# A change to a kernel

A Trainium2 kernel in raw Bass. Each change is traced through the code before it is run; then its result is given, and at the end why.

## The inputs

From the reference program:

~~~python
kernel_name = 'mk_conv_seq_d1_conv_nchw512_r2_c1aab3'
_drawn_inputs = setup_inputs
def setup_inputs(seed: int=0):
    np.random.seed(seed)
    _w = jnp.asarray
    def _rec_inputs():
        import jax
        import jax.numpy as jnp
        _gk = jax.random.key(seed)
        x = 7.22e-05 + 1 * jax.random.normal(jax.random.fold_in(_gk, 1), (4, 256, 32, 32), jnp.float32)
        return x
    x = _rec_inputs()
    def _L0_conv_setup():
        import jax, jax.numpy as jnp
        import numpy as np
        C = 256
        CQK = C // 8
        key = jax.random.key(seed)
        ks = jax.random.split(key, 7)
        s = 0.02
        x = jax.random.normal(ks[0], (4, C, 32, 32), dtype=jnp.float32)
        Wq = jax.random.normal(ks[1], (CQK, C), dtype=jnp.float32) * s
        bq = jnp.zeros((CQK,), dtype=jnp.float32)
        Wk = jax.random.normal(ks[2], (CQK, C), dtype=jnp.float32) * s
        bk = jnp.zeros((CQK,), dtype=jnp.float32)
        Wv = jax.random.normal(ks[3], (C, C), dtype=jnp.float32) * s
        bv = jnp.zeros((C,), dtype=jnp.float32)
        return {'x': x, 'Wq': Wq, 'bq': bq, 'Wk': Wk, 'bk': bk, 'Wv': Wv, 'bv': bv}
    _L0_conv_all = _L0_conv_setup()
    _L0_conv_in = {k: v for k, v in _L0_conv_all.items() if k in ('Wq', 'bq', 'Wk', 'bk', 'Wv', 'bv')}
    del _L0_conv_all
    return {'x': x, 'L0_conv_Wq': _L0_conv_in['Wq'], 'L0_conv_bq': _L0_conv_in['bq'], 'L0_conv_Wk': _L0_conv_in['Wk'], 'L0_conv_bk': _L0_conv_in['bk'], 'L0_conv_Wv': _L0_conv_in['Wv'], 'L0_conv_bv': _L0_conv_in['bv']}
def setup_inputs(seed=0):
    import zlib
    import numpy as np
    out = dict(_drawn_inputs(seed))
    spreads = {'L0_conv_bq': (0.0, 0.8), 'L0_conv_bk': (0.0, 0.8), 'L0_conv_bv': (0.0, 0.1)}
    factors = {'L0_conv_Wq': 4.268, 'L0_conv_Wk': 4.042, 'L0_conv_Wv': 3.241}
    for name, (base, spread) in spreads.items():
        noise = np.random.default_rng([zlib.crc32(name.encode()), seed]).standard_normal(out[name].shape)
        drawn = base * np.exp(spread * noise) if base else spread * noise
        out[name] = jnp.asarray(drawn.astype(out[name].dtype))
    for name, factor in factors.items():
        out[name] = (out[name] * factor).astype(out[name].dtype)
    return out
~~~

## The kernel

This version passes the check below.

~~~python
from contextlib import ExitStack
import concourse.bass as bass
from concourse import mybir
def nonlocal_attention(nc, x, wqk_t, bias_qk, wv_t, bv, out):
    fp32 = mybir.dt.float32
    fp32r = mybir.dt.float32r
    ALU = mybir.AluOpType
    ACT = mybir.ActivationFunctionType
    AX = mybir.AxisListType
    P = 128
    BATCH, C, N = x.shape
    CQK = C // 8
    CT = C // P
    HALF = N // 2
    QUARTER = N // 4
    JT = N // P
    TH = JT // 2
    VT = HALF // C
    PER = 2 * JT
    TILES = BATCH * PER
    RING = 8
    AHEAD = 2
    SHIFT = 3 * CQK
    K_A = SHIFT
    K_B = SHIFT + 2
    DMA = 16
    HI, LO = 0, 1
    def cut_by_act(n):
        return n % PER in ((0, 1, 9, 11) if n < PER else (0, 9, 11))
    def split_by_pool(n):
        return n % PER in (0, 9, 11, 13)
    S, QK, V, ROW = "scores", "project q, k", "project v", "shifts to rows"
    FRONT = {0: (S, 6, 0), 1: (S, 7, 0), 2: (QK, 0, 1), 3: (QK, 1, 1),
             7: (S, 0, 1), 8: (S, 1, 1), 9: (S, 2, 1), 10: (S, 3, 1), 11: (V, 0, 1),
             12: (S, 4, 1), 14: (S, 5, 1), 15: (V, 1, 1)}
    SLOT = {item[:2]: n % 2 for n, item in enumerate(FRONT.values())}
    FIRST_FRONT = FRONT | {0: (S, 5, 0), 1: (S, 6, 0), 2: (S, 7, 0), 3: (QK, 0, 1), 4: (QK, 1, 1)}
    ROWS = {5: (ROW, 1, 0), 13: (ROW, 0, 1)}
    CUT_X = (5, 6, 7, 8)
    SPLIT_X = 12
    x_v = x.rearrange("b (t p) n -> b p t n", p=P)
    out_v = out.rearrange("b (t p) n -> b p t n", p=P)
    ctx = ExitStack()
    with ctx:
        def sb(name, shape, dt=fp32):
            return ctx.enter_context(nc.sbuf_tensor(name, shape, dt))
        def sem(name):
            return ctx.enter_context(nc.semaphore(name))
        x_sb = sb("x_sb", [P, BATCH, CT, N])
        x_hi = sb("x_hi", [P, 2, CT, N], fp32r)
        x_lo = sb("x_lo", [P, 2, CT, N], fp32r)
        wqk = sb("wqk", [P, CT, P])
        wqk_hi = sb("wqk_hi", [P, CT, P], fp32r)
        wqk_lo = sb("wqk_lo", [P, CT, P], fp32r)
        wqk_pair = sb("wqk_pair", [P, CT, P], fp32r)
        qk_rest = sb("qk_rest", [P, N])
        wv = sb("wv", [P, CT, C])
        wv_hi = sb("wv_hi", [P, CT, C], fp32r)
        wv_lo = sb("wv_lo", [P, CT, C], fp32r)
        bias = sb("bias", [P, 2])
        idle = sb("idle", [P, HALF], mybir.dt.bfloat16)
        bv_sb = sb("bv_sb", [P, CT])
        eye = sb("eye", [P, P])
        eye_r = sb("eye_r", [P, P], fp32r)
        qk_parts = sb("qk_parts", [P, N], fp32r)
        q_a = sb("q_a", [P, N], fp32r)
        k_a = sb("k_a", [P, N], fp32r)
        q_b = sb("q_b", [P, N], fp32r)
        k_b = sb("k_b", [P, N], fp32r)
        v_hi = sb("v_hi", [P, JT, C], fp32r)
        v_lo = sb("v_lo", [P, JT, C], fp32r)
        dump = sb("dump", [P, 2, N])
        negmax = sb("negmax", [P, JT])
        rowsum = sb("rowsum", [P, JT])
        logsum = sb("logsum", [P, JT])
        shift = sb("shift", [P, JT])
        shift_parts = sb("shift_parts", [P, JT, 2], fp32r)
        w_full = sb("w_full", [P, RING, HALF])
        w_hi = sb("w_hi", [P, RING, HALF], fp32r)
        w_lo = sb("w_lo", [P, RING, HALF], fp32r)
        o_sb = sb("o_sb", [P, 2, CT, HALF])
        acc = ctx.enter_context(nc.psum_tensor("acc", [P, CT, HALF], fp32))
        st = ctx.enter_context(nc.psum_tensor("st", [P, 2, HALF], fp32))
        slot = [ctx.enter_context(nc.psum_tensor(f"slot{i}", [P, N], fp32)) for i in range(2)]
        x0_in = [sem(f"x0_in{i}") for i in range(3)]
        x1_in = sem("x1_in")
        x_in = sem("x_in")
        wqk_in = sem("wqk_in")
        wv_in = sem("wv_in")
        bias_in = sem("bias_in")
        bv_in = sem("bv_in")
        idle_made = sem("idle_made")
        eye_made = sem("eye_made")
        eye_cut = sem("eye_cut")
        ones_put = sem("ones_put")
        wqk_cut = sem("wqk_cut")
        wqk_split = sem("wqk_split")
        pair_made = sem("pair_made")
        wv_cut = sem("wv_cut")
        wv_split = sem("wv_split")
        x0_cut = sem("x0_cut")
        x0_split = sem("x0_split")
        x1_cut = sem("x1_cut")
        x1_split = sem("x1_split")
        x_cut = sem("x_cut")
        x_split = sem("x_split")
        k_hi_put = sem("k_hi_put")
        k_lo_put = sem("k_lo_put")
        q_hi_put = sem("q_hi_put")
        q_lo_put = sem("q_lo_put")
        q_dup_put = sem("q_dup_put")
        qk_ready = sem("qk_ready")
        qk_cut_done = sem("qk_cut_done")
        qk_rested = sem("qk_rested")
        qk_split = sem("qk_split")
        qa_in = [sem("qa_in0"), sem("qa_in1")]
        ka_in = [sem("ka_in0"), sem("ka_in1")]
        qb_in = [sem("qb_in0"), sem("qb_in1")]
        q_dup_in = [sem("q_dup_in0"), sem("q_dup_in1")]
        k_dup_in = [sem("k_dup_in0"), sem("k_dup_in1")]
        kb_in = [sem("kb_in0"), sem("kb_in1")]
        scores_ready = sem("scores_ready")
        negmax_ready = sem("negmax_ready")
        rowsum_ready = sem("rowsum_ready")
        logsum_ready = sem("logsum_ready")
        shift_full = sem("shift_full")
        shift_cut = sem("shift_cut")
        shift_ready = sem("shift_ready")
        row_ready = sem("row_ready")
        row_put = sem("row_put")
        v_ready = sem("v_ready")
        v_cut = sem("v_cut")
        v_cut_dve = sem("v_cut_dve")
        v_split = sem("v_split")
        st_ready = sem("st_ready")
        exp_done = sem("exp_done")
        w_cut_act = sem("w_cut_act")
        w_cut_dve = sem("w_cut_dve")
        w_split_pool = sem("w_split_pool")
        w_split_dve = sem("w_split_dve")
        av_done = sem("av_done")
        acc0_ready = sem("acc0_ready")
        acc_read = sem("acc_read")
        out_sent = [sem("out_sent0"), sem("out_sent1")]
        def cols(h):
            return slice(h * HALF, (h + 1) * HALF)
        def quarter(i):
            return slice(i * QUARTER, (i + 1) * QUARTER)
        def piece(i):
            return i // 2, cols(i % 2)
        def front(b, s):
            what, k, image = ((FRONT if b else FIRST_FRONT) | ROWS).get(s, (None, 0, 0))
            return (what, k, image) if b + image < BATCH else (None, 0, 0)
        def flat(banks):
            return banks[:, :, :].rearrange("p i n -> p (i n)")
        FIRST_HOME = {0: flat(acc), 1: flat(st), 2: slot[0][:, :], 3: flat(acc),
                      4: slot[1][:, :], 5: slot[0][:, :], 6: slot[1][:, :], 7: slot[0][:, :]}
        FIRST_V = (slot[1][:, cols(1)], st[:, 1, :], slot[0][:, cols(0)], slot[0][:, cols(1)])
        def s_home(b, t):
            return FIRST_HOME[t] if b == 0 else slot[SLOT[S, t]][:, :]
        def v_home(b, i):
            return FIRST_V[i] if b == 0 else slot[SLOT[V, i // 2]][:, cols(i % 2)]
        def qk_home(b, h):
            return slot[1 - SLOT[QK, h] if b == 1 else SLOT[QK, h]][:, 0:HALF]
        def blocks(engine, dst, row, src_row, h, done):
            engine.dma_start(dst[row * CQK:(row + 1) * CQK, cols(h)].bitcast(fp32),
                             qk_parts[src_row * CQK:(src_row + 1) * CQK, cols(h)].bitcast(fp32)).then_inc(done, DMA)
        CUT_COUNT, SPLIT_COUNT = [], []
        for n in range(TILES):
            CUT_COUNT.append(sum(cut_by_act(m) == cut_by_act(n) for m in range(n + 1)))
            SPLIT_COUNT.append(sum(split_by_pool(m) == split_by_pool(n) for m in range(n + 1)))
        def wait_w_cut(engine, n):
            engine.wait_ge(w_cut_act if cut_by_act(n) else w_cut_dve, CUT_COUNT[n])
        def wait_w_split(engine, n):
            engine.wait_ge(w_split_pool if split_by_pool(n) else w_split_dve, SPLIT_COUNT[n])
        def wait_ring(engine, n):
            if n >= RING:
                engine.wait_ge(av_done, n - RING + 1)
        block = ctx.enter_context(nc.Block())
        @block.sync
        def _(sp):
            sp.dma_start(x_sb[:, 0, 0, :], x_v[0, :, 0, :]).then_inc(x0_in[0], DMA)
            for h in range(2):
                sp.dma_start(x_sb[:, 0, 1, cols(h)], x_v[0, :, 1, cols(h)]).then_inc(x0_in[1 + h], DMA)
            sp.dma_start(wv[:, :, :], wv_t.rearrange("(t p) m -> p t m", p=P)).then_inc(wv_in, DMA)
            sp.dma_start(x_sb[:, 1, :, :], x_v[1]).then_inc(x1_in, DMA)
            def first_stacks(b):
                sp.wait_ge(scores_ready, JT * b)
                for h in range(2):
                    sp.wait_ge(kb_in[h], DMA * b)
                    sp.wait_ge(qb_in[h], DMA * b)
                for h in range(2):
                    sp.wait_ge(qk_cut_done, 2 * (b - 1) + h + 1)
                    blocks(sp, k_a, 0, 0, h, ka_in[h])
                    blocks(sp, q_a, 0, 1, h, qa_in[h])
                for h in range(2):
                    sp.wait_ge(qk_split, 2 * (b - 1) + h + 1)
                    blocks(sp, k_a, 1, 2, h, ka_in[h])
                    blocks(sp, q_a, 2, 3, h, qa_in[h])
            def second_stack(dst, src, h, done):
                sp.dma_start(dst[0:SHIFT, cols(h)].bitcast(fp32), src[0:SHIFT, cols(h)].bitcast(fp32)).then_inc(done, DMA)
            for h in range(2):
                sp.wait_ge(k_lo_put, h + 1)
                sp.wait_ge(k_hi_put, h + 1)
                second_stack(k_b, k_a, h, kb_in[h])
                sp.wait_ge(q_lo_put, h + 2)
                sp.wait_ge(q_dup_put, h + 1)
                second_stack(q_b, q_a, h, qb_in[h])
            for b in range(2, BATCH):
                sp.dma_start(x_sb[:, b, :, :], x_v[b]).then_inc(x_in, DMA)
                sp.wait_ge(x_in, DMA * (b - 1))
            def send(b, h):
                sp.wait_ge(acc_read, 2 * (2 * b + h) + 2)
                sp.dma_start(out_v[b, :, :, cols(h)], o_sb[:, h, :, :]).then_inc(out_sent[h], DMA)
            for b in range(BATCH - 1):
                first_stacks(b + 1)
                sp.wait_ge(st_ready, PER * b + JT)
                sp.wait_ge(qa_in[0], 2 * DMA * (b + 1))
                sp.wait_ge(q_dup_in[0], DMA * (b + 1))
                second_stack(q_b, q_a, 0, qb_in[0])
                send(b, 0)
                sp.wait_ge(st_ready, PER * b + JT + TH)
                sp.wait_ge(ka_in[0], 2 * DMA * (b + 1))
                sp.wait_ge(k_dup_in[0], DMA * (b + 1))
                second_stack(k_b, k_a, 0, kb_in[0])
                sp.wait_ge(st_ready, PER * b + PER)
                sp.wait_ge(ka_in[1], 2 * DMA * (b + 1))
                sp.wait_ge(k_dup_in[1], DMA * (b + 1))
                second_stack(k_b, k_a, 1, kb_in[1])
                sp.wait_ge(qa_in[1], 2 * DMA * (b + 1))
                sp.wait_ge(q_dup_in[1], DMA * (b + 1))
                second_stack(q_b, q_a, 1, qb_in[1])
                send(b, 1)
            send(BATCH - 1, 0)
            for c in range(CT):
                sp.wait_ge(acc_read, 4 * BATCH - 1 + c)
                sp.dma_start(out_v[BATCH - 1, :, c, cols(1)], o_sb[:, 1, c, :]).then_inc(out_sent[1], DMA)
            for h in range(2):
                sp.wait_ge(out_sent[h], DMA * (BATCH + h))
        @block.gpsimd
        def _(pool):
            nc.gpsimd.memset(eye[:, :], 0.0).then_inc(eye_made, 1)
            pool.wait_ge(eye_made, 1)
            nc.gpsimd.affine_select(out=eye[:, :], in_=eye[:, :], compare_op=ALU.not_equal, fill=1.0,
                                    base=0, pattern=[[-1, P]], channel_multiplier=1).then_inc(eye_made, 1)
            pool.wait_ge(eye_made, 2)
            nc.gpsimd.tensor_copy(eye_r[:, :], eye[:, :]).then_inc(eye_cut, 1)
            pool.wait_ge(eye_cut, 1)
            nc.gpsimd.memset(k_b[SHIFT:K_B, :].bitcast(fp32), 1.0).then_inc(ones_put, 1)
            pool.wait_ge(ones_put, 1)
            pool.dma_start(bv_sb[:, :], bv).then_inc(bv_in, DMA)
            def put_q_dup(h):
                pool.wait_ge(q_hi_put, h + 1)
                nc.gpsimd.tensor_copy(q_a[0:CQK, cols(h)],
                                      q_a[2 * CQK:3 * CQK, cols(h)].bitcast(fp32)).then_inc(q_dup_put, 1)
            def second_blocks(b, h):
                pool.wait_ge(scores_ready, JT * b)
                pool.wait_ge(kb_in[h], DMA * b)
                pool.wait_ge(qb_in[h], DMA * b)
                pool.wait_ge(qk_cut_done, 2 * (b - 1) + h + 1)
                blocks(pool, k_a, 2, 0, h, k_dup_in[h])
                blocks(pool, q_a, 1, 1, h, q_dup_in[h])
            def split_w(n):
                if not split_by_pool(n):
                    return
                pool.wait_ge(exp_done, n + 1)
                wait_w_cut(pool, n)
                wait_ring(pool, n)
                r = n % RING
                nc.gpsimd.tensor_tensor(w_lo[:, r, :], w_full[:, r, :],
                                        w_hi[:, r, :].bitcast(fp32), ALU.subtract).then_inc(w_split_pool, 1)
            def prepare_x1(i):
                if i == 0:
                    pool.wait_ge(x1_in, DMA)
                nc.gpsimd.tensor_copy(x_hi[:, 1, :, quarter(i)], x_sb[:, 1, :, quarter(i)]).then_inc(x1_cut, 1)
                pool.wait_ge(x1_cut, i + 1)
                nc.gpsimd.tensor_tensor(x_lo[:, 1, :, quarter(i)], x_sb[:, 1, :, quarter(i)],
                                        x_hi[:, 1, :, quarter(i)].bitcast(fp32), ALU.subtract).then_inc(x1_split, 1)
            for half, (parts, made) in enumerate(((wqk_hi, wqk_cut), (wqk_lo, wqk_split))):
                pool.wait_ge(made, 1)
                nc.gpsimd.tensor_copy(
                    wqk_pair[:, :, half * 2 * CQK:(half + 1) * 2 * CQK].rearrange("p c (g r) -> p c g r", g=2),
                    parts[:, :, :].bitcast(fp32).rearrange("p c (g d r) -> p c g d r", g=2, d=2)[:, :, :, 0, :],
                ).then_inc(pair_made, 1)
            pool.wait_ge(pair_made, 2)
            pool.wait_ge(x0_split, 4)
            pool.wait_ge(wv_in, DMA)
            nc.gpsimd.tensor_copy(wv_hi[:, :, :], wv[:, :, :]).then_inc(wv_cut, 1)
            pool.wait_ge(wv_cut, 1)
            nc.gpsimd.tensor_tensor(wv_lo[:, :, :], wv[:, :, :], wv_hi[:, :, :].bitcast(fp32),
                                    ALU.subtract).then_inc(wv_split, 1)
            pool.wait_ge(wv_split, 1)
            put_q_dup(0)
            pool.wait_ge(q_dup_put, 1)
            prepare_x1(0)
            pool.wait_ge(x1_split, 1)
            put_q_dup(1)
            pool.wait_ge(q_dup_put, 2)
            for i in range(1, 3):
                prepare_x1(i)
            pool.wait_ge(shift_ready, 1)
            prepare_x1(3)
            for n in range(TILES):
                if n % PER == JT and n // PER + 1 < BATCH:
                    for h in range(2):
                        second_blocks(n // PER + 1, h)
                split_w(n)
        @block.scalar
        def _(act):
            act.dma_start(wqk[:, :, :], wqk_t.rearrange("(t p) m -> p t m", p=P)).then_inc(wqk_in, DMA)
            act.dma_start(bias[:, :], bias_qk).then_inc(bias_in, DMA)
            act.preload_act_table_set("natural_log_exp_and_others")
            for i in range(4):
                c, part = piece(i)
                act.wait_ge(x0_in[max(0, i - 1)], DMA)
                nc.scalar.activation(x_hi[:, 0, c, part], x_sb[:, 0, c, part], ACT.Copy).then_inc(x0_cut, 1)
            def cut_qk(b, h):
                act.wait_ge(qk_ready, 2 * b + h + 1)
                act.wait_ge(qb_in[h], DMA * b)
                act.wait_ge(kb_in[h], DMA * b)
                nc.scalar.activation(qk_parts[0:2 * CQK, cols(h)], qk_home(b, h)[0:2 * CQK, :],
                                     ACT.Identity, bias=bias[0:2 * CQK, 1:2]).then_inc(qk_cut_done, 1)
            def sum_exp(b, t):
                act.wait_ge(negmax_ready, JT * b + t + 1)
                if b == 0 and t in (2, 3):
                    act.wait_ge(rowsum_ready, t - 1)
                nc.scalar.activation(dump[:, t % 2, :], s_home(b, t), ACT.Exp,
                                     bias=negmax[:, t:t + 1], accum_out=rowsum[:, t:t + 1]).then_inc(rowsum_ready, 1)
            def log_sums(b, h):
                act.wait_ge(rowsum_ready, JT * b + TH * h + TH)
                nc.scalar.activation(logsum[:, TH * h:TH * h + TH], rowsum[:, TH * h:TH * h + TH],
                                     ACT.Ln).then_inc(logsum_ready, 1)
            def put_rows(b, h):
                act.wait_ge(row_ready, 2 * b + h + 1)
                nc.scalar.activation(q_b[SHIFT:K_B, cols(h)], st[0:2, 0, :], ACT.Copy).then_inc(row_put, 1)
            def first_cut_v(i):
                act.wait_ge(v_ready, i + 1)
                nc.scalar.activation(v_hi[:, VT * i:VT * i + VT, :],
                                     v_home(0, i).rearrange("p (j c) -> p j c", c=C), ACT.Copy).then_inc(v_cut, 1)
            def cut_v(b, i):
                act.wait_ge(v_ready, 4 * b + i + 1)
                act.wait_ge(av_done, PER * (b - 1) + JT + VT * i + VT)
                nc.scalar.activation(v_hi[:, VT * i:VT * i + VT, :],
                                     v_home(b, i).rearrange("p (j c) -> p j c", c=C), ACT.Copy).then_inc(v_cut, 1)
            def exp(n):
                r, j = n % RING, n % JT
                act.wait_ge(st_ready, n + 1)
                if cut_by_act(n):
                    wait_ring(act, n)
                    nc.scalar.activation(w_hi[:, r, :], st[:, j % 2, :], ACT.Exp).then_inc(w_cut_act, 1)
                if n >= RING:
                    wait_w_split(act, n - RING)
                nc.scalar.activation(w_full[:, r, :], st[:, j % 2, :], ACT.Exp).then_inc(exp_done, 1)
            def cut_x(b, i):
                if i == 0:
                    act.wait_ge(x_in, DMA * (b - 1))
                    act.wait_ge(v_ready, 4 * (b - 1))
                nc.scalar.activation(x_hi[:, b % 2, :, quarter(i)], x_sb[:, b, :, quarter(i)],
                                     ACT.Copy).then_inc(x_cut, 1)
            def put_k_hi(h):
                act.wait_ge(qk_ready, h + 1)
                nc.scalar.activation(k_a[0:2 * CQK, cols(h)], qk_home(0, h)[0:2 * CQK, :],
                                     ACT.Identity, bias=bias[0:2 * CQK, 0:1]).then_inc(k_hi_put, 1)
            def put_q_hi(h):
                nc.scalar.activation(q_a[2 * CQK:3 * CQK, cols(h)], qk_home(0, h)[2 * CQK:3 * CQK, :],
                                     ACT.Identity, bias=bias[2 * CQK:3 * CQK, 0:1]).then_inc(q_hi_put, 1)
            act.wait_ge(bias_in, DMA)
            put_k_hi(0)
            put_k_hi(1)
            put_q_hi(0)
            put_q_hi(1)
            for t in range(TH):
                sum_exp(0, t)
            log_sums(0, 0)
            first_cut_v(1)
            put_rows(0, 0)
            first_cut_v(2)
            exp(0)
            first_cut_v(3)
            exp(1)
            def turn(b):
                for s in range(PER):
                    if PER * b + s + AHEAD < TILES:
                        exp(PER * b + s + AHEAD)
                    if b == 0 and s == 0:
                        sum_exp(0, TH)
                    what, k, image = front(b, s)
                    if what == ROW:
                        put_rows(b + image, k)
                    if s in CUT_X and b + 2 < BATCH:
                        cut_x(b + 2, CUT_X.index(s))
                    what, t, image = front(b, s - 1)
                    if what == S:
                        sum_exp(b + image, t)
                        if t % TH == TH - 1:
                            log_sums(b + image, t // TH)
                    what, k, image = front(b, s)
                    if what == QK:
                        cut_qk(b + 1, k)
                    if what == V:
                        for i in (2 * k, 2 * k + 1):
                            cut_v(b + 1, i)
            for b in range(BATCH):
                turn(b)
        @block.vector
        def _(dve):
            nc.vector.memset(idle[:, :], 0.0).then_inc(idle_made, 1)
            dve.wait_ge(wqk_in, DMA)
            nc.vector.tensor_copy(wqk_hi[:, :, :], wqk[:, :, :]).then_inc(wqk_cut, 1)
            dve.wait_ge(wqk_cut, 1)
            nc.vector.tensor_tensor(wqk_lo[:, :, :], wqk[:, :, :], wqk_hi[:, :, :].bitcast(fp32),
                                    ALU.subtract).then_inc(wqk_split, 1)
            for i in range(4):
                c, part = piece(i)
                dve.wait_ge(x0_cut, i + 1)
                nc.vector.tensor_tensor(x_lo[:, 0, c, part], x_sb[:, 0, c, part],
                                        x_hi[:, 0, c, part].bitcast(fp32), ALU.subtract).then_inc(x0_split, 1)
            def split_x(b, i):
                dve.wait_ge(x_cut, 4 * (b - 2) + i + 1)
                nc.vector.tensor_tensor(x_lo[:, b % 2, :, quarter(i)], x_sb[:, b, :, quarter(i)],
                                        x_hi[:, b % 2, :, quarter(i)].bitcast(fp32), ALU.subtract).then_inc(x_split, 1)
            def put_k_lo(h):
                dve.wait_ge(k_hi_put, h + 1)
                nc.vector.scalar_tensor_tensor(
                    out=k_a[2 * CQK:3 * CQK, cols(h)], in0=qk_home(0, h)[0:CQK, :], scalar=bias[0:CQK, 0:1],
                    in1=k_a[0:CQK, cols(h)].bitcast(fp32), op0=ALU.add, op1=ALU.subtract).then_inc(k_lo_put, 1)
            def put_q_lo(part):
                h = part.start // HALF
                rows = slice(2 * CQK, 3 * CQK)
                dve.wait_ge(q_hi_put, h + 1)
                nc.vector.scalar_tensor_tensor(
                    out=q_a[CQK:2 * CQK, part], in0=qk_home(0, h)[rows, part.start - h * HALF:part.stop - h * HALF],
                    scalar=bias[rows, 0:1], in1=q_a[rows, part].bitcast(fp32),
                    op0=ALU.add, op1=ALU.subtract).then_inc(q_lo_put, 1)
            def split_qk(b, h):
                dve.wait_ge(qk_cut_done, 2 * (b - 1) + h + 1)
                nc.vector.scalar_tensor_tensor(
                    out=qk_rest[2 * CQK:P, cols(h)], in0=qk_home(b, h)[0:2 * CQK, :],
                    scalar=bias[0:2 * CQK, 1:2], in1=qk_parts[0:2 * CQK, cols(h)].bitcast(fp32),
                    op0=ALU.add, op1=ALU.subtract).then_inc(qk_rested, 1)
            def add_rest(b, h):
                dve.wait_ge(qk_rested, 2 * (b - 1) + h + 1)
                nc.vector.tensor_tensor(qk_parts[2 * CQK:P, cols(h)], qk_home(b, h)[2 * CQK:P, :],
                                        qk_rest[2 * CQK:P, cols(h)], ALU.add).then_inc(qk_split, 1)
            def row_max(b, t):
                dve.wait_ge(scores_ready, JT * b + t + 1)
                nc.vector.tensor_reduce(out=negmax[:, t:t + 1], in_=s_home(b, t),
                                        op=ALU.max, axis=AX.X, negate=True).then_inc(negmax_ready, 1)
            def shifts(b, h):
                part = slice(TH * h, TH * h + TH)
                dve.wait_ge(logsum_ready, 2 * b + h + 1)
                nc.vector.tensor_tensor(shift[:, part], negmax[:, part], logsum[:, part],
                                        ALU.subtract).then_inc(shift_full, 1)
                dve.wait_ge(shift_full, 2 * b + h + 1)
                nc.vector.tensor_copy(shift_parts[:, part, HI], shift[:, part]).then_inc(shift_cut, 1)
                dve.wait_ge(shift_cut, 2 * b + h + 1)
                nc.vector.tensor_tensor(shift_parts[:, part, LO], shift[:, part],
                                        shift_parts[:, part, HI].bitcast(fp32), ALU.subtract).then_inc(shift_ready, 1)
            def first_cut_v():
                dve.wait_ge(v_ready, 1)
                nc.vector.tensor_copy(v_hi[:, 0:VT, :],
                                      v_home(0, 0).rearrange("p (j c) -> p j c", c=C)).then_inc(v_cut_dve, 1)
            def split_v(b, i):
                if b == 0 and i == 0:
                    dve.wait_ge(v_cut_dve, 1)
                else:
                    dve.wait_ge(v_cut, 4 * b + i)
                nc.vector.tensor_tensor(v_lo[:, VT * i:VT * i + VT, :],
                                        v_home(b, i).rearrange("p (j c) -> p j c", c=C),
                                        v_hi[:, VT * i:VT * i + VT, :].bitcast(fp32), ALU.subtract).then_inc(v_split, 1)
            def cut_w(n):
                if cut_by_act(n):
                    return
                r = n % RING
                dve.wait_ge(exp_done, n + 1)
                wait_ring(dve, n)
                nc.vector.tensor_copy(w_hi[:, r, :], w_full[:, r, :]).then_inc(w_cut_dve, 1)
            def split_w(n):
                if split_by_pool(n):
                    return
                r = n % RING
                dve.wait_ge(exp_done, n + 1)
                wait_w_cut(dve, n)
                wait_ring(dve, n)
                nc.vector.tensor_tensor(w_lo[:, r, :], w_full[:, r, :],
                                        w_hi[:, r, :].bitcast(fp32), ALU.subtract).then_inc(w_split_dve, 1)
            def finish(b, h, c):
                if c == 0:
                    dve.wait_ge(acc0_ready, 2 * b + h + 1)
                    if b:
                        dve.wait_ge(out_sent[h], DMA * b)
                else:
                    dve.wait_ge(av_done, PER * b + JT * h + JT)
                nc.vector.scalar_tensor_tensor(out=o_sb[:, h, c, :], in0=acc[:, c, :], scalar=bv_sb[:, c:c + 1],
                                               in1=x_sb[:, b, c, cols(h)], op0=ALU.add, op1=ALU.add).then_inc(acc_read, 1)
            dve.wait_ge(bias_in, DMA)
            put_k_lo(0)
            put_k_lo(1)
            put_q_lo(slice(0, P))
            put_q_lo(slice(P, HALF))
            for t in range(TH):
                row_max(0, t)
            put_q_lo(cols(1))
            first_cut_v()
            shifts(0, 0)
            split_v(0, 0)
            split_v(0, 1)
            split_v(0, 2)
            row_max(0, TH)
            split_v(0, 3)
            for n in range(AHEAD):
                cut_w(n)
                split_w(n)
            dve.wait_ge(bv_in, DMA)
            def turn(b):
                for s in range(PER):
                    n = PER * b + s + AHEAD
                    what, k, image = front(b, s - 1)
                    before, t, its = front(b, s - 2)
                    if s == SPLIT_X and b + 2 < BATCH:
                        for i in range(4):
                            split_x(b + 2, i)
                    if before == S and t % TH == TH - 1:
                        shifts(b + its, t // TH)
                    if s % JT == JT - 1:
                        for c in range(CT):
                            finish(b, s // JT, c)
                    if n < TILES:
                        cut_w(n)
                    if what == QK:
                        split_qk(b + 1, k)
                    if n < TILES:
                        split_w(n)
                    if what == QK:
                        add_rest(b + 1, k)
                    if what == V:
                        for i in (2 * k, 2 * k + 1):
                            split_v(b + 1, i)
                    what, k, image = front(b, s)
                    if what == S:
                        row_max(b + image, k)
                    if s == PER - 1 and b + 1 < BATCH:
                        for i in (2, 3):
                            split_v(b + 1, i)
            for b in range(BATCH):
                turn(b)
        @block.tensor
        def _(pe):
            def group(dst, terms):
                for i, (lhs, rhs) in enumerate(terms):
                    last = nc.tensor.matmul(dst, lhs, rhs, start=(i == 0), stop=(i == len(terms) - 1))
                return last
            def project_qk(b, h):
                if b == 1:
                    pe.wait_ge(x1_split, 2 * h + 2)
                else:
                    pe.wait_ge(x_split, 4 * (b - 2) + 2 * h + 2)
                pe.wait_ge(rowsum_ready, JT * b - 1 + h)
                pe.wait_ge(pair_made, 2)
                def both_halves(c):
                    return nc.tensor.matmul(qk_home(b, h), wqk_pair[:, c, :], x_hi[:, b % 2, c, cols(h)],
                                            start=(c == 0), stop=(c == CT - 1))
                both_halves(0)
                for c in range(CT):
                    nc.tensor.matmul(qk_home(b, h)[0:2 * CQK, :], wqk_pair[:, c, 0:2 * CQK],
                                     x_lo[:, b % 2, c, cols(h)], start=False, stop=False)
                both_halves(CT - 1).then_inc(qk_ready, 1)
            def first_project_qk(i):
                c, part = piece(i)
                dst = qk_home(0, i % 2)
                if i == 0:
                    pe.wait_ge(wqk_cut, 1)
                pe.wait_ge(x0_cut, i + 1)
                nc.tensor.matmul(dst, wqk_hi[:, c, :], x_hi[:, 0, c, part], start=(c == 0), stop=False)
                if i == 0:
                    pe.wait_ge(wqk_split, 1)
                nc.tensor.matmul(dst, wqk_lo[:, c, :], x_hi[:, 0, c, part], start=False, stop=False)
                pe.wait_ge(x0_split, i + 1)
                last = nc.tensor.matmul(dst, wqk_hi[:, c, :], x_lo[:, 0, c, part], start=False, stop=(c == CT - 1))
                if c == CT - 1:
                    last.then_inc(qk_ready, 1)
            def scores(b, t):
                if t == 0:
                    pe.wait_ge(qa_in[0], 2 * DMA * b)
                    pe.wait_ge(q_dup_in[0], DMA * b)
                    for h in range(2):
                        pe.wait_ge(ka_in[h], 2 * DMA * b)
                        pe.wait_ge(k_dup_in[h], DMA * b)
                elif t in (2, 3):
                    pe.wait_ge(rowsum_ready, JT * b + t - 1)
                elif t in (4, 6):
                    pe.wait_ge(rowsum_ready, JT * b + t)
                if t == TH:
                    pe.wait_ge(qa_in[1], 2 * DMA * b)
                    pe.wait_ge(q_dup_in[1], DMA * b)
                if t in (5, 7):
                    pe.wait_ge(v_split, 4 * b + t - 3)
                for h in range(2):
                    last = nc.tensor.matmul(s_home(b, t)[:, cols(h)], q_a[0:K_A, t * P:(t + 1) * P],
                                            k_a[0:K_A, cols(h)], start=True, stop=True)
                last.then_inc(scores_ready, 1)
            def first_scores(t):
                if t == 1:
                    pe.wait_ge(q_lo_put, 2)
                elif t == 3:
                    pe.wait_ge(rowsum_ready, 1)
                elif t == TH:
                    pe.wait_ge(q_dup_put, 2)
                    pe.wait_ge(q_lo_put, 3)
                    pe.wait_ge(v_split, 1)
                elif t == TH + 1:
                    pe.wait_ge(v_split, 4)
                elif t > TH + 1:
                    pe.wait_ge(rowsum_ready, t - 1)
                for h in range(2):
                    if t == 0:
                        pe.wait_ge(k_lo_put, h + 1)
                    if t == 0 and h == 0:
                        pe.wait_ge(q_lo_put, 1)
                        pe.wait_ge(q_dup_put, 1)
                    last = nc.tensor.matmul(s_home(0, t)[:, cols(h)], q_a[0:K_A, t * P:(t + 1) * P],
                                            k_a[0:K_A, cols(h)], start=True, stop=True)
                last.then_inc(scores_ready, 1)
            def v_tile(b, t):
                px = slice(t * P, (t + 1) * P)
                terms = [(xs[:, b % 2, c, px], w[:, c, :]) for c in range(CT)
                         for xs, w in ((x_hi, wv_hi), (x_hi, wv_lo), (x_lo, wv_hi))]
                last = group(v_home(b, t // VT)[:, t % VT * C:(t % VT + 1) * C], terms)
                if t % VT == VT - 1:
                    last.then_inc(v_ready, 1)
            def project_v(b, g):
                pe.wait_ge(rowsum_ready, JT * b + 3 + 2 * g)
                for t in range(TH * g, TH * g + TH):
                    v_tile(b, t)
            def rows(b, h, first=False):
                pe.wait_ge(shift_ready, 2 * b + h + 1)
                if first:
                    pe.wait_ge(eye_cut, 1)
                    pe.wait_ge(ones_put, 1)
                else:
                    pe.wait_ge(exp_done, PER * b + JT * h - 1)
                for t in range(TH):
                    last = nc.tensor.matmul(st[0:2, 0, t * P:(t + 1) * P], shift_parts[:, TH * h + t, :],
                                            eye_r[:, :], start=True, stop=True)
                last.then_inc(row_ready, 1)
            def scores_t(n):
                b, h, j = n // PER, n % PER // JT, n % JT
                if n >= 2:
                    pe.wait_ge(exp_done, n - 1)
                if j == 0:
                    pe.wait_ge(row_put, 2 * b + h + 1)
                    pe.wait_ge(qb_in[h], DMA * (b + 1))
                    if h == 0:
                        pe.wait_ge(kb_in[0], DMA * (b + 1))
                if j == TH and h == 0:
                    pe.wait_ge(kb_in[1], DMA * (b + 1))
                nc.tensor.matmul(st[:, j % 2, :], k_b[0:K_B, j * P:(j + 1) * P], q_b[0:K_B, cols(h)],
                                 start=True, stop=True).then_inc(st_ready, 1)
            def weigh_v(b, h, j):
                n = PER * b + JT * h + j
                r = j % RING
                if h == 0 and j % VT == 0:
                    pe.wait_ge(v_split, 4 * b + 1 + j // VT)
                wait_w_cut(pe, n)
                for c in range(CT):
                    ch = slice(c * P, (c + 1) * P)
                    if j == 0 and n:
                        pe.wait_ge(acc_read, 2 * (2 * b + h) + c - 1)
                    for v in (v_hi, v_lo):
                        nc.tensor.matmul(acc[:, c, :], v[:, j, ch], w_hi[:, r, :],
                                         start=(j == 0 and v is v_hi), stop=False)
                    if j == JT - 1 and c == 0:
                        wait_w_split(pe, n)
                        nc.tensor.matmul(acc[:, c, :], v_hi[:, j, ch], w_lo[:, r, :],
                                         start=False, stop=True).then_inc(acc0_ready, 1)
                wait_w_split(pe, n)
                for c in range(1 if j == JT - 1 else 0, CT):
                    last = nc.tensor.matmul(acc[:, c, :], v_hi[:, j, c * P:(c + 1) * P], w_lo[:, r, :],
                                            start=False, stop=(j == JT - 1))
                last.then_inc(av_done, 1)
            def keep_busy(count, n):
                for i in range(count):
                    nc.tensor.matmul(st[:, 0, 0:n], idle[:, 0:P], idle[:, 0:n], start=True, stop=True)
            pe.wait_ge(idle_made, 1)
            keep_busy(18, QUARTER)
            for i in range(4):
                first_project_qk(i)
            keep_busy(24, P)
            for t in range(3):
                first_scores(t)
            pe.wait_ge(wv_split, 1)
            v_tile(0, 0)
            v_tile(0, 1)
            first_scores(3)
            pe.wait_ge(rowsum_ready, 2)
            v_tile(0, 2)
            v_tile(0, 3)
            pe.wait_ge(rowsum_ready, 3)
            v_tile(0, 4)
            v_tile(0, 5)
            rows(0, 0, True)
            v_tile(0, 6)
            scores_t(0)
            first_scores(TH)
            v_tile(0, 7)
            pe.wait_ge(v_split, 2)
            scores_t(1)
            def turn(b):
                for s in range(PER):
                    if PER * b + s + AHEAD < TILES:
                        scores_t(PER * b + s + AHEAD)
                    what, k, image = front(b, s)
                    if what == ROW:
                        rows(b + image, k)
                    weigh_v(b, s // JT, s % JT)
                    if what == S:
                        if b + image:
                            scores(b + image, k)
                        else:
                            first_scores(k)
                    elif what == QK:
                        project_qk(b + 1, k)
                    elif what == V:
                        project_v(b + 1, k)
            for b in range(BATCH):
                turn(b)
_OUT = (4, 256, 32, 32)
def kernel(x, L0_conv_Wq, L0_conv_bq, L0_conv_Wk, L0_conv_bk, L0_conv_Wv, L0_conv_bv):
    import numpy as np
    import concourse.bacc as bacc
    from concourse.bass_utils import run_bass_kernel_spmd
    x, wq, bq, wk, bk, wv, bv = (np.asarray(a) for a in (
        x, L0_conv_Wq, L0_conv_bq, L0_conv_Wk, L0_conv_bk, L0_conv_Wv, L0_conv_bv))
    images, channels = x.shape[:2]
    arrays = {
        "x": np.ascontiguousarray(x.reshape(images, channels, -1)),
        "wqk_t": np.ascontiguousarray(np.concatenate([wk, wk, wq, wq], axis=0).T),
        "bias_qk": np.ascontiguousarray(np.stack([np.concatenate([bk, bk, bq, bq]),
                                                  np.concatenate([bk, bq, bk, bq])], axis=1)),
        "wv_t": np.ascontiguousarray(wv.T),
        "bv": np.ascontiguousarray(bv.reshape(-1, 128).T),
    }
    nc = bacc.Bacc("TRN2", target_bir_lowering=False, num_devices=1)
    args = [nc.dram_tensor(n, a.shape, mybir.dt.from_np(a.dtype), kind="ExternalInput").ap() for n, a in arrays.items()]
    out = nc.dram_tensor("out", arrays["x"].shape, mybir.dt.float32, kind="ExternalOutput").ap()
    nonlocal_attention(nc, *args, out)
    r = run_bass_kernel_spmd(nc, [arrays], core_ids=[0])
    return r.results[0]["out"].reshape(x.shape)
~~~

## The check

Each version is built for the chip and then run in the instruction-level simulator with its race detector on. The run must end, and the outputs must be finite and agree with the reference within bounds. A version can fail by a data race, a semaphore race, a deadlock, NaN or inf, wrong values, a read of memory that it has not written, or a refusal by the build. The simulator fills memory that was never written with NaN and refuses most reads of bytes that still belong to an earlier tile.

## Change 1, to the kernel above

~~~diff
--- before.py
+++ after.py
@@ -195,7 +195,8 @@
                     blocks(sp, q_a, 0, 1, h, qa_in[h])
                 for h in range(2):
                     sp.wait_ge(qk_split, 2 * (b - 1) + h + 1)
-                    blocks(sp, k_a, 1, 2, h, ka_in[h])
+                    if h == 0:
+                        blocks(sp, k_a, 1, 2, h, ka_in[h])
                     blocks(sp, q_a, 2, 3, h, qa_in[h])
             def second_stack(dst, src, h, done):
                 sp.dma_start(dst[0:SHIFT, cols(h)].bitcast(fp32), src[0:SHIFT, cols(h)].bitcast(fp32)).then_inc(done, DMA)
@@ -224,7 +225,8 @@
                 sp.wait_ge(k_dup_in[0], DMA * (b + 1))
                 second_stack(k_b, k_a, 0, kb_in[0])
                 sp.wait_ge(st_ready, PER * b + PER)
-                sp.wait_ge(ka_in[1], 2 * DMA * (b + 1))
+                sp.wait_ge(ka_in[1], DMA * (b + 1))
+                sp.wait_ge(k_lo_put, 2 + b + 1)
                 sp.wait_ge(k_dup_in[1], DMA * (b + 1))
                 second_stack(k_b, k_a, 1, kb_in[1])
                 sp.wait_ge(qa_in[1], 2 * DMA * (b + 1))
@@ -440,8 +442,14 @@
                     op0=ALU.add, op1=ALU.subtract).then_inc(qk_rested, 1)
             def add_rest(b, h):
                 dve.wait_ge(qk_rested, 2 * (b - 1) + h + 1)
-                nc.vector.tensor_tensor(qk_parts[2 * CQK:P, cols(h)], qk_home(b, h)[2 * CQK:P, :],
-                                        qk_rest[2 * CQK:P, cols(h)], ALU.add).then_inc(qk_split, 1)
+                k_lo, q_lo = slice(2 * CQK, 3 * CQK), slice(3 * CQK, P)
+                rows = q_lo if h == 1 else slice(2 * CQK, P)
+                nc.vector.tensor_tensor(qk_parts[rows, cols(h)], qk_home(b, h)[rows, :],
+                                        qk_rest[rows, cols(h)], ALU.add).then_inc(qk_split, 1)
+                if h == 1:
+                    dve.wait_ge(scores_ready, JT * b)
+                    nc.vector.tensor_tensor(k_a[CQK:2 * CQK, cols(1)], qk_home(b, 1)[k_lo, :],
+                                            qk_rest[k_lo, cols(1)], ALU.add).then_inc(k_lo_put, 1)
             def row_max(b, t):
                 dve.wait_ge(scores_ready, JT * b + t + 1)
                 nc.vector.tensor_reduce(out=negmax[:, t:t + 1], in_=s_home(b, t),
@@ -583,8 +591,9 @@
                 if t == 0:
                     pe.wait_ge(qa_in[0], 2 * DMA * b)
                     pe.wait_ge(q_dup_in[0], DMA * b)
+                    pe.wait_ge(k_lo_put, 2 + b)
                     for h in range(2):
-                        pe.wait_ge(ka_in[h], 2 * DMA * b)
+                        pe.wait_ge(ka_in[h], (2 - h) * DMA * b)
                         pe.wait_ge(k_dup_in[h], DMA * b)
                 elif t in (2, 3):
                     pe.wait_ge(rowsum_ready, JT * b + t - 1)
~~~

### Trace

**1. The hunks, in order.**
- `first_stacks`: the `k_a` row-1 block DMA (parts row 2, `k_lo`) is issued only for h == 0. `ka_in[1]` loses one increment per image.
- sp loop: the wait before `second_stack(k_b, k_a, 1, ...)` becomes `ka_in[1] >= DMA*(b+1)`, with a new `k_lo_put >= 2+b+1`.
- `add_rest`: for h == 1 the sum into `qk_parts` covers partitions 96:128 only. After it, a new add reads `qk_home(b,1)[64:96]` and `qk_rest[64:96, cols(1)]`, writes `k_a[32:64, cols(1)]`, and increments `k_lo_put`, behind a wait on `scores_ready`.
- `scores`, t == 0: new wait `k_lo_put >= 2+b`; the `ka_in` thresholds become 32b for h=0 and 16b for h=1.

**2. Are the values the same?** N=1024, HALF=512, CQK=32, JT=8, PER=16. The removed DMA `blocks(sp, k_a, 1, 2, 1, ...)` copied `qk_parts[64:96, 512:1024]` to `k_a[32:64, 512:1024]`. Those parts rows held home[64:96] + `qk_rest[64:96]`. The new add forms that same sum and writes the same 32x512 destination, also in fp32r, so the rounding takes place once in both forms. Nothing else reads parts row 2 for h=1: `blocks` uses source rows 0 and 1 (hi), 2 for `k_lo` and 3 for `q_lo`. The values agree.

**3. Operand legality.** The new `tensor_tensor` has one PSUM input at partition 64, one SBUF input at partition 64, and an SBUF output at partition 32. All have 32 partitions and 512 columns. The Trainium skill limits a VectorE instruction to one PSUM tensor input, which holds here. The hang it describes needs two SBUF tensor inputs in different quadrants, and there is only one SBUF input. Input and output starting in different quadrants is also the form of `split_qk` (0 to 64). The narrowed first add uses 96:128 for all three operands. `rows` is local to `add_rest`, so the PE function of that name is untouched.

**4. `ka_in[1]` counts.** The remaining increment is row 0, 16 per image for images 1, 2 and 3, giving totals 16, 32, 48. PE waits for 16b: 16, 32, 48. sp, with its b one lower, waits for 16(b+1): 16, 32, 48. `ka_in[0]` still gets two per image, against 32b. No other line waits on `ka_in[1]`. A wait cannot be met by a later image's copy, because `first_stacks` first waits for `scores_ready` of the whole earlier image. The counts close exactly.

**5. `k_lo_put` counts.** `put_k_lo(0)` and `put_k_lo(1)` bring it to 2. `add_rest(1,1)` makes 3, then 4, then 5. PE waits for 2+b: 3, 4, 5. sp waits for 3, 4, 5. The start-up waits `k_lo_put >= h+1` are met by the first two. All increments come from DVE in program order, so no value is ambiguous.

**6. Does the DVE write hit readers of the old `k_a[32:64, cols(1)]`?** Two readers exist. The first is PE: `scores` of image b-1, and `dve.wait_ge(scores_ready, JT*b)` covers all eight. The second is the DMA `second_stack(k_b, k_a, 1, kb_in[1])` of image b-1, and `add_rest` has no wait on `kb_in[1]`. The chain must supply it: `add_rest` waits on `qk_rested`, whose increment is on `split_qk`; that waits `qk_cut_done >= 2(b-1)+2`, and the incrementing `cut_qk(b,1)` ran after `act.wait_ge(kb_in[h], DMA * b)` with h=1. For b=1 this needs 16, the full completion of image 0's copy. For b=3 it needs 48, the third copy. An increment of the full 16 means landed data, so the DMA's read is over. This hazard is ordered through ACT.

**7. Do new readers see the write?** `scores(b,0)` waits `k_lo_put >= 2+b`, so PE reads rows 32:64 after the add completes; t = 1..7 follow in PE order. The h=1 copy to `k_b` waits for row 0 (`ka_in[1]`), row 1 (`k_lo_put`) and row 2 (`k_dup_in[1]`), so all 96 source rows are covered. The concurrent DMA writes to `cols(1)` of `k_a` go to partitions 0:32 and 64:96, disjoint from 32:64.

**8. Reuse of the PSUM home.** The old `ka_in[1] >= 32b` also told PE that the reads of `qk_home(b,1)` were over. For b=1, `qk_home(1,1)` is `slot[0]`, and S0 of image 1 also lands in `slot[0]`. Its first matmul now rests on `k_lo_put >= 3`, which the last add raises. Is the first add's read also over? `qa_in[1]` is waited on only at t == TH, so the order must come from DVE. The first add's inputs start in quadrant 3 and the second's in quadrant 2; by the Trainium skill's held rule an instruction whose input start quadrant changes begins only when every earlier Vector instruction has finished. So the second add's completion covers the first. For b=2,3 the home is `slot[1]`, first reused by S1, after S0's wait. No bank conflict remains.

**9. `qk_rest` and `qk_parts` reuse.** `split_qk(b+1,1)` rewrites `qk_rest` only after `qk_cut_done`, which needs `kb_in[1]` of image b, whose DMA followed `k_lo_put`. Parts rows 96:128 are rewritten after `cut_qk` waited on `qb_in[1]`, which followed `qa_in[1]`. Both hold.

**10. Can the new waits block?** In turn(0), `first_scores(7)` is at s=2, QK1 at s=4 and `add_rest(1,1)` on DVE at s=5. `row_max(0,7)`, at DVE s=2, has already waited for `scores_ready >= 8`, so the new wait is met on arrival. In later turns S7 is at s=1, QK1 at s=3 and the add at s=4, against 16 and 24. PE reaches `scores(b,0)` at s=7. It formerly needed `qk_split` plus a DMA from the same DVE position, so no new cycle appears. `qk_split` still rises once per half, so sp's waits of 2 per image are met; the last call is for image 3.

**11. Weighing.** The riskiest access is the DVE write of `k_a[32:64, cols(1)]` against the previous image's copy to `k_b`. `act.wait_ge(kb_in[h], DMA * b)` in `cut_qk` closes it, by way of `qk_cut_done` and `qk_rested`. Next is reuse of `slot[0]` at image 1, closed by `pe.wait_ge(k_lo_put, 2 + b)`. Counts, values and operands all agree, so the forecast is that the run ends cleanly with matching outputs.

Verdict before the run: it passes the check (chance of passing: 92 in 100).

### Result

The version passed the check. It also gave the right result on a Trainium2 chip.

## Why change 1 passed

A near version failed with a data race:

~~~text
PsumBankConflict: PSUM bank conflict (core 0): PE WRITE(slot0) and the earlier DVE READ(slot0) both use PSUM bank 4, partitions 96-127, and nothing orders them: the earlier instruction is DVE instruction #49 and engine PE is only synchronized with DVE instructions through #48.
Prior Instruction I-844 : DVE TensorTensor out=[dt.float32r@qk_parts_set+98816:[[1024, 32], [1, 512]]] in=[dt.float32@slot0_set+98304:[[1024, 32], [1, 512]], dt.float32@qk_rest_set+98816:[[1024, 32], [1, 512]]] op=AluOpType.add  update:S[qk_split]++1
[cut]
~~~

From that version to this one:

~~~diff
--- before.py
+++ after.py
@@ -444,11 +444,11 @@
                 dve.wait_ge(qk_rested, 2 * (b - 1) + h + 1)
                 k_lo, q_lo = slice(2 * CQK, 3 * CQK), slice(3 * CQK, P)
+                rows = q_lo if h == 1 else slice(2 * CQK, P)
+                nc.vector.tensor_tensor(qk_parts[rows, cols(h)], qk_home(b, h)[rows, :],
+                                        qk_rest[rows, cols(h)], ALU.add).then_inc(qk_split, 1)
                 if h == 1:
                     dve.wait_ge(scores_ready, JT * b)
                     nc.vector.tensor_tensor(k_a[CQK:2 * CQK, cols(1)], qk_home(b, 1)[k_lo, :],
                                             qk_rest[k_lo, cols(1)], ALU.add).then_inc(k_lo_put, 1)
-                rows = q_lo if h == 1 else slice(2 * CQK, P)
-                nc.vector.tensor_tensor(qk_parts[rows, cols(h)], qk_home(b, h)[rows, :],
-                                        qk_rest[rows, cols(h)], ALU.add).then_inc(qk_split, 1)
             def row_max(b, t):
                 dve.wait_ge(scores_ready, JT * b + t + 1)
~~~

The riskiest place is the reuse of `slot[0]` at image 1. `qk_home(1,1)` is `slot[0]`, and `scores(1,0)` writes there next. Before the change, PE's wait on `ka_in[1]` for 32 reached back through the row-1 DMA to `qk_split`, so both halves of the rest sum had been read. Now that wait asks for 16, which only the row-0 DMA supplies, and the DVE link is `pe.wait_ge(k_lo_put, 2 + b)`, which needs 3.

In this version the q-rows add, `qk_home(b, h)[rows, :]` over 96:128, comes first and the add that raises `k_lo_put` second. The wait therefore covers both reads.

The near version issued them the other way round. Its message names the q-rows add, DVE instruction #49, updating `qk_split`, while PE is "only synchronized with DVE instructions through #48". #48 is likely the `k_lo` add, and the PE write likely `scores(1,0)`; the printed part of the message names neither.

The rule that a wait covers the engine's instructions through the signalling one comes from the message. The Trainium skill's page on VectorE gives a basis on the chip: the second add's PSUM input starts in another quadrant than the first's, so it is held until earlier Vector instructions finish. The PSUM page makes the unordered pair a real collision hazard; no run of the near version on a chip is shown.

The trace in hindsight. The forecast was right. Step 8 decided it: it asked whether the first add's read of `slot[0]` is over when `k_lo_put` reaches 3, and closed it by DVE order and the change of start quadrant from 3 to 2. The near version's message bears out that this was the place.

One wording in step 8 is false: "`qa_in[1]` is waited on only at t == TH". That holds for PE; sp also has `sp.wait_ge(qa_in[1], 2 * DMA * (b + 1))`. The conclusion stands, since that wait does not hold back `scores(1,0)`.

The counts recompute: `ka_in[1]` 16, 32, 48; `k_lo_put` 3, 4, 5; `scores_ready` 8, 16, 24. The pass and the chip run agree with steps 2 and 3 on values and operands.

To carry over. When a change replaces a wait that reached back through a DMA by a semaphore on one of several engine reads of a PSUM bank, check that the signalling instruction is the last of those reads in the engine's order, and that a skill page or the message supports the completion order assumed.
